# A change to a kernel

A Trainium2 kernel in raw Bass. Each change is traced through the code before it is run; then its result is given, and at the end why.

## The inputs

From the reference program:

~~~python
kernel_name = 'mk_xattn_ffn_d1_seqx_r4_f50d2b'
~~~

The reference program's inputs, by name, type and shape:

~~~text
x: float32 [8, 256, 512]
ctx_2048: float32 [8, 256, 512]
mask_Bx1x2048_fk1: float32 [8, 1, 512]
L0_xattn_Wq: float32 [256, 256]
L0_xattn_bq: float32 [256]
L0_xattn_Wk: float32 [256, 256]
L0_xattn_bk: float32 [256]
L0_xattn_Wv: float32 [256, 256]
L0_xattn_bv: float32 [256]
L0_ffn_gate_w: float32 [8, 512]
L0_ffn_w1: float32 [8, 704, 512]
L0_ffn_w2: float32 [8, 512, 352]
~~~

## The kernel

This version passes the check below. Parts that the changes do not touch are left out, as marked.

~~~python
from contextlib import ExitStack
import numpy as np
import concourse.bass as bass
from concourse import mybir
F32 = mybir.dt.float32
BF16 = mybir.dt.bfloat16
U32 = mybir.dt.uint32
I32 = mybir.dt.int32
ALU = mybir.AluOpType
ACT = mybir.ActivationFunctionType
X = mybir.AxisListType.X
B, C, T = 8, 256, 512
H, D = 16, 16
P = 128
UNITS = B * C // P
UH = P // D
NEG = 1.0e6
SCALE = 1.0 / float(np.sqrt(D))
EPS = 1e-5
E, I = 8, 352
# ... lines 21 to 26 left out
BIAS_ROW = D * len(PAIRS)
MAX_ROW = BIAS_ROW + 1
GROUP = 32
RAW_ROWS = BIAS_ROW + 1
ALL_ROWS = MAX_ROW + 3
# ... lines 32 to 34 left out
WRING = 3
ICHUNKS = [(0, 128), (128, 128), (256, 96)]
# ... lines 37 to 43 stand in the diff
    return 0 <= n < UNITS
def half(n):
    return n % 2
# ... lines 47 to 52 left out
class Count:
    def __init__(self, sem, events, step=1):
        self.sem, self.step, self.no = sem, step, {}
        if callable(events):
            events = [(n, name) for n in range(FIRST, LAST + 1) for name in events(n)]
        for event in events:
            self.no[event] = len(self.no) + 1
    def at(self, n, name, back=0):
        no = self.no.get((n, name))
        return None if no is None or no <= back else (no - back) * self.step
# ... lines 63 to 78 stand in the diff
        max_ = [(n, ("max", m)) for m in pairs_of(n, s)]
        ev += max_[:1]
        if s == 7 and has(n - 2):
            ev.append((n, "ranks"))
# ... lines 83 to 95 stand in the diff
    return [(s, j) for s in range(8) for j in range(4)] if has(n) else []
def build(nc, x, ctxt, mask, maskc, maskd, wq, wk, wv, bq, bk, bv, gate, w1, w2, ident, ut, iotas, out):
    top = ExitStack()
    with top:
        def dram(name, shape, dt):
            return nc.dram_tensor(name, shape, dt, kind="Internal").ap()
        stack_d = dram("stack_d", [2, 2, len(PAIRS), D, UH, T], BF16)
        mf_d = dram("mf_d", [2, T], F32)
        mrow_d = dram("mrow_d", [B, 2, 4, T], BF16)
        pv_d = dram("pv_d", [2, 2, 4, 32, T], F32)
        recip_d = dram("recip_d", [2, UH, T], F32)
# ... lines 107 to 111 left out
        idf = ksb("idf", [P, P], F32)
# ... lines 113 to 120 left out
        def load_expert(eng, e, chunk):
            at = (e % WRING) * WN
            if chunk < 4:
                o = at + chunk * 2 * I
                eng.dma_start(wring[:, o:o + 2 * I], w1[e, chunk * P:chunk * P + P, :]
# ... lines 126 to 135 left out
        experts(nc, load_expert, wring, weights_in, out, routed_d, idf, tab, ends, pairi)
def attention(nc, load_expert, x, ctxt, mask, maskc, maskd, wq, wk, wv, bq, bk, bv, gate, ident, ut, iotas,
              out, stack_d, mf_d, mrow_d, pv_d, recip_d, routed_d, idf, counts, io, tab, ends, pairi, pad):
    st = ExitStack()
    with st:
        def sb(name, shape, dt=F32):
            return st.enter_context(nc.sbuf_tensor(name, shape, dt))
        def sem(name):
            return st.enter_context(nc.semaphore(name))
        upper = sb("upper", [P, P], BF16)
# ... lines 146 to 161 left out
        qkf = sb("qkf", [P, 2, 2, T])
        rest = sb("rest", [P, 2, T])
        parts = sb("parts", [P, 2, 3, T], BF16)
        qk = [sb(f"qk{i}", [P, 2, UH, T], BF16) for i in range(2)]
        qs, ks = ([t[:, side] for t in qk] for side in range(2))
        vp = [sb(f"vp{i}", [P, 4, UH, 32]) for i in range(2)]
# ... lines 168 to 175 stand in the diff
        rb = sb("rb", [P, T])
        xr = sb("xr", [P, T])
# ... lines 178 to 190 left out
        vt = sb("vt", [P, 4, P])
        utf = sb("utf", [P, P])
        before = sb("before", [P, E], BF16)
        first = sb("first", [1, E], BF16)
        junk = sb("junk", [P, 2, E])
        f = sb("f", [P, 6, E])
# ... lines 197 to 203 stand in the diff
        posf = sb("posf", [P, 2])
        pos = sb("pos", [P, 2, 2], U32)
        tiles = [st.enter_context(nc.psum_tensor(f"tile{i}", [P, 2, T], F32)) for i in range(NSLOT)]
        sc = [st.enter_context(nc.psum_tensor(f"sc{i}", [P, T], F32)) for i in range(NSC)]
        pvb = st.enter_context(nc.psum_tensor("pvb", [P, T], F32))
# ... lines 209 to 212 left out
        const_loaded = sem("const_loaded")
        const_made = sem("const_made")
        mask_made = sem("mask_made")
        mf_kept = sem("mf_kept")
        qf_in = sem("qf_in")
# ... lines 218 to 221 left out
        def of(ahead, *names):
            return lambda n: list(names) if has(n + ahead) else []
        ready = Count(sem("tile_ready"), TILES)
        drained = Count(sem("tile_drained"), [t for t in TILES if t[1] != "xT"])
        xt_out = Count(sem("xt_out"), of(-2, "xT"))
        scored = Count(sem("scored"), step_events)
        exped = Count(sem("exped"), step_events)
        pved = Count(sem("pved"), of(0, *range(8)))
        pv_out = Count(sem("pv_out"), of(0, 0, 1))
        pv_kept = [Count(sem(f"pv_kept{g}"), of(0, "g"), 16) for g in range(2)]
        x_in = [Count(sem(f"x_in{h}"), lambda n, h=h: ["x"] if has(n + 5) and half(n + 5) == h else [], 16)
                for h in range(2)]
        ctx_in = Count(sem("ctx_in"), lambda n: ["c"] if half(n) and has(n + 3) else [], 32)
        stats = Count(sem("stats"), of(5, "s", "a"))
        rstd = Count(sem("rstd"), of(5, "eps", "pow"))
        normed = Count(sem("normed"), of(5, "n"))
        split = [Count(sem(f"split{side}"), of(3 - side, 0, 1, 2, 3)) for side in range(2)]
# ... lines 239 to 246 stand in the diff
        post_in = Count(sem("post_in"), of(-1, "p"), 32)
        rb_in = Count(sem("rb_in"), of(-1, "rb"), 16)
        post = Count(sem("post"), of(-1, "mul", "x1"))
        x1_kept = Count(sem("x1_kept"), of(-2, "x"), 16)
        stats2 = Count(sem("stats2"), of(-2, "s", "a"))
        rstd2 = Count(sem("rstd2"), of(-2, "eps", "pow"))
        normed2 = Count(sem("normed2"), of(-2, 0, 1))
        choice = Count(sem("choice"), of(-2, "v8", "i8", "i8f", "sel", "selb"))
        gate_exp = Count(sem("gate_exp"), of(-2, "e"))
        place = Count(sem("place"), of(-2, "p0", "pos"))
        summed = Count(sem("summed"), of(-3, "s"))
        counted = sem("counted")
        weight = Count(sem("weight"), of(-3, "t", "ex1", "w0", "w1"))
        routed = Count(sem("routed"), of(-3, 0, 1), 16)
# ... lines 261 to 267 left out
        const = ((idf[:, :], ident),
                 (wv_s[:, :, :], wv.rearrange("(c p) o -> p c o", p=P)),
                 (bv_s[:, :], bv.rearrange("(o c) -> o c", o=1).broadcast_to([P, C])),
                 (mc[:, :, :], maskc),
                 (utf[:, :], ut),
                 (gate_s[:, :, :], gate.rearrange("(c p) e -> p c e", p=P)),
                 (md[:, :, :], maskd))
        CONST = 16 * len(const)
        MADE = 6
# ... lines 277 to 284 stand in the diff
                w = u + 3
                rows_ = slice(batch(w) * C, batch(w) * C + C)
                if (due := ready.at(u - 1, "v")) is not None:
                    sp.wait_ge(ready.sem, due)
                if (due := drained.at(u - 3, "k")) is not None:
                    sp.wait_ge(drained.sem, due)
                sp.dma_start(cin[:, parity(w)], ctxt[rows_, :].rearrange("(c p) t -> p c t", p=P)
                             ).then_inc(ctx_in.sem, 16)
                sp.dma_start(mb[:, parity(w), :], mask[batch(w):batch(w) + 1, :].broadcast_to([P, T])
                             ).then_inc(ctx_in.sem, 16)
            def load_x(u):
                w = u + 5
                if (due := normed.at(u - 2, "n")) is not None:
                    sp.wait_ge(normed.sem, due)
                sp.dma_start(xin[:, half(w), :], x[rows(w), :]).then_inc(x_in[half(w)].sem, 16)
            def stack(w, g):
                if (due := scored.at(w - 2, (4 * g + 3, 3))) is not None:
                    sp.wait_ge(scored.sem, due)
                heads = slice(4 * g, 4 * g + 4)
                sp.dma_start(qk[half(w)][0:BIAS_ROW, :, heads, :],
                             stack_d[half(w), :, :, :, heads, :].rearrange("s i d h t -> (i d) s h t")
                             ).then_inc(stacked[g].sem, 16)
                sp.dma_start(qk[half(w)][BIAS_ROW:BIAS_ROW + 1, :, heads, :],
                             mrow_d[batch(w):batch(w) + 1]).then_inc(stacked[g].sem, 16)
            def keep_split(u, side):
                w = u + 3 - side
                if (due := stacked[1].at(w - 3, "g")) is not None:
                    sp.wait_ge(stacked[1].sem, due)
                sp.wait_ge(split[side].sem, split[side].at(u, 3))
                for first, n, part in RUNS:
                    if side == 0:
                        src = parts[:, 0, part:part + 1, :].broadcast_to([P, n, T])
                    else:
                        src = parts[:, 1, 0:n, :]
                    sp.dma_start(stack_d[half(w), side, first:first + n].rearrange("i d h t -> (d h) i t"), src
                                 ).then_inc(split_kept[side].sem, 16)
            def store_product(u, g):
                sp.wait_ge(pv_out.sem, pv_out.at(u, g))
                if (due := den_in.at(u - 1, "d")) is not None:
                    sp.wait_ge(den_in.sem, due)
                if (due := post_in.at(u - 1, "p")) is not None:
# ... lines 326 to 332 left out
            def load_product(u):
# ... lines 334 to 337 left out
                if (due := rec_made.at(u - 1, "r")) is not None:
                    sp.wait_ge(rec_made.sem, due)
                sp.dma_start(den[:, :], product[:, D, :].rearrange("h (j t) -> h j t", t=32)
                              ).then_inc(den_in.sem, 16)
                if (due := post.at(u - 1, "x1")) is not None:
                    sp.wait_ge(post.sem, due)
                sp.dma_start(num[:, :], product[:, 0:D, :]).then_inc(post_in.sem, 16)
# ... lines 345 to 349 left out
            def load_recip(u):
                sp.wait_ge(rec_kept.sem, rec_kept.at(u, "k"))
                if (due := post.at(u - 1, "mul")) is not None:
# ... lines 353 to 365 stand in the diff
                if u and has(u + 1):
                    stack(u + 1, 1)
                if half(u) and has(u + 3):
                    load_ctx(u)
                if has(u + 5):
                    load_x(u)
                for n in (2 * u - 2, 2 * u - 1):
                    if 0 <= n < WRING * CHUNKS:
# ... lines 374 to 387 stand in the diff
                    sp.wait_ge(split_kept[0].sem, split_kept[0].at(u - 1, "k"))
                    sp.wait_ge(split_kept[1].sem, split_kept[1].at(u, "k"))
# ... lines 390 to 392 left out
                if has(u - 1):
                    load_recip(u)
# ... lines 395 to 401 stand in the diff
                                 ).then_inc(padded, 16)
                sp.dma_start(out[TOKENS:TOKENS + P, :], pad[:, 0:T]).then_inc(padded, 16)
            load_x(-5)
            load_x(-4)
            load_ctx(-3)
            sp.wait_ge(mask_made, 2)
            sp.dma_start(mf_d[:, :], mf[:, :, :]).then_inc(mf_kept, 16)
# ... lines 409 to 418 stand in the diff
                             ).then_inc(mrow_kept, 16)
            keep_split(-3, 0)
            keep_split(-2, 1)
# ... lines 422 to 424 left out
            sp.wait_ge(split_kept[1].sem, split_kept[1].at(-2, "k"))
            stack(0, 0)
# ... lines 427 to 441 stand in the diff
                    sp.wait_ge(const_made, MADE)
# ... lines 443 to 452 left out
        def _(pool):
            def ones_of(h):
                pool.memset(ks[h][96:128, :, :], 1.0).then_inc(ones_made, 1)
                pool.wait_ge(ones_made, 2 * h + 1)
                pool.memset(vp[h][:, :, :, D:], 1.0).then_inc(ones_made, 1)
                pool.wait_ge(ones_made, 2 * h + 2)
            def values_out(u):
                w = u + 1
                pool.wait_ge(const_loaded, CONST)
                pool.wait_ge(drained.sem, drained.at(u, "v"))
                if (due := pved.at(u - 1, 7)) is not None:
                    pool.wait_ge(pved.sem, due)
                pool.tensor_tensor(vp[half(w)][:, :, :, 0:D],
                                   vt[:, :, :].rearrange("p c (h d) -> p c h d", d=D),
                                   mc[:, batch(w), :].rearrange("p (c a b) -> p c a b", a=1, b=1)
                                   .broadcast_to([P, 4, UH, D]), ALU.mult).then_inc(vmade.sem, 1)
            def scatter(u):
                v = u - 3
                pool.wait_ge(const_made, MADE)
                pool.wait_ge(ready.sem, ready.at(u - 1, "ranks"))
                pool.tensor_tensor(before[:, :], before[:, :], selb[:, :], ALU.add).then_inc(summed.sem, 1)
                pool.tensor_copy(xa[:, half(v), :, T + 1:T + 2],
                                 io[:, 80 + v:81 + v].rearrange("p (a o) -> p a o", a=1)
                                 .broadcast_to([P, 2, 1])).then_inc(weight.sem, 1)
# ... lines 477 to 493 left out
            def batch_rstd(u):
                at = ln[:, half(u + 5), :]
                pool.wait_ge(stats.sem, stats.at(u, "a"))
                pool.tensor_scalar(at[:, 9:10], at[:, 7:8], EPS, None, ALU.add).then_inc(rstd.sem, 1)
                pool.wait_ge(rstd.sem, rstd.at(u, "eps"))
                pool.tensor_tensor(at[:, 8:9], at[:, 9:10], io[:, 1:2], ALU.pow).then_inc(rstd.sem, 1)
# ... lines 500 to 504 left out
            def part(u, side):
                w = u + 3 - side
                src = qkf[:, half(w), side, :]
                done = split[side]
                at = u - side
                pool.wait_ge(drained.sem, drained.at(at, "qk"[side]))
                if (due := split_kept[side].at(u - 1, "k")) is not None:
# ... lines 512 to 522 left out
            def residual(u):
# ... lines 524 to 528 left out
                if (due := x1_kept.at(u - 1, "x")) is not None:
                    pool.wait_ge(x1_kept.sem, due)
                if (due := normed2.at(u - 1, 1)) is not None:
# ... lines 532 to 535 left out
            batch_rstd(-5)
            batch_rstd(-4)
# ... lines 538 to 553 stand in the diff
                    values_out(u)
                if has(u - 3):
                    scatter(u)
                if has(u + 5):
                    batch_rstd(u)
                if has(u + 3):
                    part(u, 0)
# ... lines 561 to 564 left out
        def _(act):
            def product_out(u, g):
                act.wait_ge(pved.sem, pved.at(u, 4 * g + 3))
                if (due := pv_kept[g].at(u - 1, "g")) is not None:
                    act.wait_ge(pv_kept[g].sem, due)
                nc.scalar.activation(ov[:, g, :], pvb[:, :], ACT.Copy).then_inc(pv_out.sem, 1)
            def transposed_out(u):
                act.wait_ge(ready.sem, ready.at(u, "xT"))
                if (due := drained.at(u - 1, "logits")) is not None:
                    act.wait_ge(drained.sem, due)
                nc.scalar.activation(xt[:, :, :], tiles[TILE_NO[u, "xT"] % NSLOT][:, 0, :]
                                     .rearrange("p (c o) -> p c o", c=4), ACT.Copy).then_inc(xt_out.sem, 1)
            def gate_weight(u):
                act.wait_ge(choice.sem, choice.at(u, "v8"))
                if (due := weight.at(u, "w1")) is not None:
# ... lines 580 to 582 left out
            def unit(u):
                for s in range(8):
                    for j in range(4):
                        if has(u):
                            act.wait_ge(scored.sem, scored.at(u, (s, j)))
                            if j == 0 and (due := pved.at(u, s, back=2)) is not None:
                                act.wait_ge(pved.sem, due)
                            nc.scalar.activation(pr[s % 2][:, j, :], sc[(32 * u + 4 * s + j) % NSC][:, :],
# ... lines 591 to 599 left out
            for dst, src, loaded in early:
# ... lines 601 to 607 stand in the diff
        @block.vector
        def _(dve):
            def batch_stats(u, step):
                w = u + 5
                if not has(w):
                    return
                at = ln[:, half(w), :]
                if step == 0:
                    dve.wait_ge(x_in[half(w)].sem, x_in[half(w)].at(u, "x"))
                    if (due := normed.at(u - 2, "n")) is not None:
                        dve.wait_ge(normed.sem, due)
                    dve.bn_stats(at[:, 0:6], xin[:, half(w), :]).then_inc(stats.sem, 1)
                if step == 1:
                    dve.wait_ge(stats.sem, stats.at(u, "s"))
                    dve.bn_aggr(at[:, 6:8], at[:, 0:6]).then_inc(stats.sem, 1)
            def normalize(u):
                w = u + 5
                if not has(w):
                    return
                at = ln[:, half(w), :]
                dve.wait_ge(rstd.sem, rstd.at(u, "pow"))
                if (due := ready.at(w - 7 + half(w + 1), "q")) is not None:
                    dve.wait_ge(ready.sem, due)
                dve.tensor_scalar(xh[:, parity(w), half(w), :], xin[:, half(w), :], at[:, 6:7], at[:, 8:9],
                                  ALU.subtract, ALU.mult).then_inc(normed.sem, 1)
            def token_normalize(u, j):
                v = u - 2
                if not has(v):
                    return
                dve.wait_ge(rstd2.sem, rstd2.at(u, "pow"))
                if j == 0 and (due := routed.at(u - 1, 1)) is not None:
                    dve.wait_ge(routed.sem, due)
                dve.tensor_scalar(xa[:, half(v), j, 0:T], x1[:, half(v), :], l2[:, 6:7], l2[:, 8:9],
                                  ALU.subtract, ALU.mult).then_inc(normed2.sem, 1)
            def token_stats(u, step):
                v = u - 2
                if not has(v):
                    return
                if step == 0:
                    dve.wait_ge(post.sem, post.at(u - 1, "x1"))
                    if (due := normed2.at(u - 1, 1)) is not None:
                        dve.wait_ge(normed2.sem, due)
                    dve.bn_stats(l2[:, 0:6], x1[:, half(v), :]).then_inc(stats2.sem, 1)
                if step == 1:
                    dve.wait_ge(stats2.sem, stats2.at(u, "s"))
                    dve.bn_aggr(l2[:, 6:8], l2[:, 0:6]).then_inc(stats2.sem, 1)
            def reciprocals(u, step):
# ... lines 655 to 659 left out
                if step == 1:
                    dve.wait_ge(rec_made.sem, rec_made.at(u, "r"))
                    if (due := rec_kept.at(u - 1, "k")) is not None:
# ... lines 663 to 665 left out
            def tile_of(u, name):
                dve.wait_ge(ready.sem, ready.at(u, name))
                return tiles[TILE_NO[u, name] % NSLOT]
            def maximum(u, j):
# ... lines 670 to 696 stand in the diff
                    return
                if step == 0:
                    dve.tensor_copy(lg[:, :], tile_of(u, "logits")[:, 0, 0:E]).then_inc(drained.sem, 1)
                if step == 1:
                    dve.wait_ge(drained.sem, drained.at(u, "logits"))
                    if (due := gate_exp.at(u - 1, "e")) is not None:
# ... lines 703 to 710 left out
                if step == 4:
                    dve.wait_ge(choice.sem, choice.at(u, "i8f"))
                    dve.tensor_tensor(sel[:, :, :], io[:, 8:16].rearrange("p (a e) -> p a e", a=1)
                                      .broadcast_to([P, 2, E]),
                                      i8f[:, 0:2].rearrange("p (j o) -> p j o", o=1).broadcast_to([P, 2, E]),
                                      ALU.is_equal).then_inc(choice.sem, 1)
                if step == 5:
                    dve.wait_ge(choice.sem, choice.at(u, "sel"))
                    if (due := summed.at(u, "s")) is not None:
                        dve.wait_ge(summed.sem, due)
                    dve.tensor_tensor(selb[:, :], sel[:, 0, :], sel[:, 1, :], ALU.add).then_inc(choice.sem, 1)
            def rows_of(u, step):
# ... lines 723 to 725 left out
                if step == 0:
                    t = tile_of(u, "ranks")
                    for j in range(2):
                        dve.scalar_tensor_tensor(out=junk[:, j, :], in0=sel[:, j, :], scalar=1.0,
                                                 in1=t[:, 0, 0:E], op0=ALU.mult, op1=ALU.mult,
                                                 accum_out=posf[:, j:j + 1]
                                                 ).then_inc((place, drained)[j].sem, 1)
                if step == 1:
                    dve.wait_ge(place.sem, place.at(u, "p0"))
                    dve.wait_ge(drained.sem, drained.at(u, "ranks"))
                    if (due := routed.at(u - 1, 1)) is not None:
                        dve.wait_ge(routed.sem, due)
                    dve.tensor_copy(pos[:, half(v), :], posf[:, :]).then_inc(place.sem, 1)
            def projection_out(u, side):
                w = u + 3
                if not has(w):
                    return
                t = tile_of(u, "qk"[side])
                dve.wait_ge(ctx_in.sem, ctx_in.at(w - 3 - half(w), "c"))
                if (due := split[side].at(u - 2 + side, 1)) is not None:
                    dve.wait_ge(split[side].sem, due)
                dve.scalar_tensor_tensor(
                    out=qkf[:, half(w), side, :], in0=t[:, 0, :],
                    scalar=bqk[:, side, half(w):half(w) + 1], in1=mb[:, parity(w), :],
                    op0=ALU.add, op1=ALU.mult).then_inc(drained.sem, 1)
            def values_out(u):
                w = u + 1
                if not has(w):
                    return
                t = tile_of(u, "v")
                if (due := vmade.at(u - 1, "v")) is not None:
                    dve.wait_ge(vmade.sem, due)
                dve.tensor_tensor(vt[:, :, :], t[:, 0, :].rearrange("p (c o) -> p c o", c=4),
# ... lines 759 to 803 stand in the diff
                at_ = [0]
# ... lines 805 to 820 left out
                num_n = io[0:1, 32:32 + NT].rearrange("p (n o) -> p n o", o=1).broadcast_to(nt_e)
# ... lines 822 to 825 left out
                do(dve.tensor_tensor(g0, g2, f[0:1, CUM:CUM + 1, :].broadcast_to(nt_e), ALU.is_ge))
                do(dve.tensor_tensor(g1, g0, f[0:1, SEG:SEG + 1, :].broadcast_to(nt_e), ALU.mult))
# ... lines 828 to 844 left out
            def key_parts(u):
                w = u + 2
                src = qkf[:, half(w), 1, :]
                dve.wait_ge(drained.sem, drained.at(u - 1, "k"))
# ... lines 849 to 858 left out
            dve.memset(pad[:, 0:T + 1], 0.0).then_inc(const_made, 1)
            dve.memset(ones[:, :], 1.0).then_inc(const_made, 1)
            dve.memset(before[:, :], 0.0).then_inc(const_made, 1)
            for u in (-5, -4):
                batch_stats(u, 0)
                batch_stats(u, 1)
            normalize(-5)
            normalize(-4)
            dve.wait_ge(io_in, 16)
            dve.tensor_copy(first[:, :], io[0:1, 16:24]).then_inc(const_made, 1)
            dve.tensor_scalar(pad[:, T + 1:T + 2], io[:, 0:1], float(TOKENS), None, ALU.add
                              ).then_inc(const_made, 1)
# ... lines 871 to 875 left out
            projection_out(-3, 0)
            dve.wait_ge(wk_in, 32)
            projection_out(-3, 1)
            dve.tensor_copy(mrow[:, 0, :], mall[:, :]).then_inc(mask_made, 1)
            dve.tensor_scalar(mrow[:, 1, :], mall[:, :], 1.0, NEG / SCALE, ALU.subtract, ALU.mult
                              ).then_inc(mask_made, 1)
# ... lines 882 to 910 stand in the diff
            dve.tensor_copy(counts[:, :], tiles[0][:, 0, 0:E]).then_inc(counted, 1)
# ... lines 912 to 914 left out
        def _(pe):
            def slot(u, name):
                i = TILE_NO[u, name]
                if i >= NSLOT:
                    last = TILES[i - NSLOT]
                    if last[1] == "xT":
                        pe.wait_ge(xt_out.sem, xt_out.at(*last))
                    else:
                        pe.wait_ge(drained.sem, drained.at(*last))
                return tiles[i % NSLOT]
            def scores(u, s, j):
                g, c = s // 4, s % 4
                h = 4 * g + j
# ... lines 928 to 934 stand in the diff
                                 ks[half(u)][0:ALL_ROWS, h, c * P:c * P + P],
                                 qs[half(u)][0:ALL_ROWS, h, :], start=True, stop=True
                                 ).then_inc(scored.sem, 1)
# ... lines 938 to 944 stand in the diff
                    last = nc.tensor.matmul(t[:, i, :], qs[half(w)][0:RAW_ROWS, h, c * P:c * P + P],
                                            ks[half(w)][0:RAW_ROWS, h, :], start=True, stop=True)
# ... lines 947 to 958 stand in the diff
                if s == 0:
                    pe.wait_ge(vmade.sem, vmade.at(u - 1, "v"))
                    if (due := pv_out.at(u - 1, 1)) is not None:
# ... lines 962 to 965 left out
                for i in range(4):
                    last = nc.tensor.matmul(pvb[32 * i:32 * i + 32, :], vp[half(u)][:, c, 4 * g + i, :],
                                            pr[s % 2][:, i, :], start=(c == 0), stop=(c == 3))
                last.then_inc(pved.sem, 1)
            def project(u, side):
                w = u + 3
                if not has(w):
                    return
                t = slot(u, "qk"[side])
                if side == 0:
                    pe.wait_ge(normed.sem, normed.at(w - 4 - half(w), "n"))
                else:
                    pe.wait_ge(ctx_in.sem, ctx_in.at(w - 3 - half(w), "c"))
                weight, source = ((wq_s, xh), (wk_s, cin))[side]
                for c in range(2):
                    last = nc.tensor.matmul(t[:, 0, :], weight[:, c, half(w) * P:half(w) * P + P],
                                            source[:, parity(w), c, :], start=(c == 0), stop=(c == 1))
                last.then_inc(ready.sem, 1)
            def values(u):
                w = u + 1
                if not has(w):
                    return
                t = slot(u, "v")
                for s in range(4):
                    for c in range(2):
                        last = nc.tensor.matmul(t[:, 0, s * P:s * P + P],
                                                cin[:, parity(w), c, s * P:s * P + P],
                                                wv_s[:, c, half(w) * P:half(w) * P + P],
                                                start=(c == 0), stop=(c == 1))
                last.then_inc(ready.sem, 1)
            def transpose_tokens(u):
# ... lines 997 to 999 left out
                t = slot(u, "xT")
                for c in range(4):
                    last = nc.tensor.transpose(t[:, 0, c * P:c * P + P],
                                               xa[:, half(u), 0, c * P:c * P + P], idf[:, :])
                last.then_inc(ready.sem, 1)
            def logits(u):
# ... lines 1006 to 1008 left out
                t = slot(u, "logits")
                for c in range(4):
                    last = nc.tensor.matmul(t[:, 0, 0:E], xt[:, c, :], gate_s[:, c, :],
                                            start=(c == 0), stop=(c == 3))
                last.then_inc(ready.sem, 1)
            def ranks(u):
# ... lines 1015 to 1017 left out
                t = slot(u, "ranks")
                if (due := summed.at(u, "s")) is not None:
                    pe.wait_ge(summed.sem, due)
                nc.tensor.matmul(t[:, 0, 0:E], ones[0:1, :], first[:, :], start=True, stop=False)
# ... lines 1022 to 1033 stand in the diff
                    if has(u):
                        scores(u, s, 0)
                        scores(u, s, 1)
                    for m in todo[:1]:
                        raw_scores(u, m)
# ... lines 1039 to 1045 left out
                    if s == 7:
                        ranks(u)
# ... lines 1048 to 1056 stand in the diff
                        project(u, 0)
                    if s == 4:
                        transpose_tokens(u)
# ... lines 1060 to 1066 stand in the diff
            project(-3, 0)
            pe.wait_ge(wk_in, 32)
# ... lines 1069 to 1088 stand in the diff
            pe.wait_ge(drained.sem, drained.total())
            nc.tensor.matmul(tiles[0][:, 0, 0:E], ones[:, :], before[:, :], start=True, stop=True).then_inc(counted, 1)
def experts(nc, load_expert, wring, weights_in, out, routed_d, idf, tab, ends, pairi):
    st = ExitStack()
    with st:
        def sb(name, shape, dt=F32):
            return st.enter_context(nc.sbuf_tensor(name, shape, dt))
        def sem(name):
            return st.enter_context(nc.semaphore(name))
# ... lines 1098 to 1101 left out
        at = sb("at", [P, len(ICHUNKS), P])
# ... lines 1103 to 1149 left out
        def _(dve):
# ... lines 1151 to 1195 left out
            last = last_tile(dve)
# ... lines 1197 to 1232 left out
        def _(pe):
            count = pairs(pe)
            def transpose_rows(n, k):
# ... lines 1236 to 1238 left out
                for c in range(4):
                    last = nc.tensor.transpose(xtp[:, c * P:c * P + P], xl[:, k, c * P:c * P + P], idf[:, :])
                last.then_inc(xt_ready, 1)
            def project(k, off, dst, o, done):
                for c in range(4):
                    last = nc.tensor.matmul(dst[:, 0:I], xt[k][:, c, :],
                                            wring[:, bass.ds(off + (c * 2 * I + o), I)],
                                            start=(c == 0), stop=(c == 3))
                last.then_inc(done, 1)
# ... lines 1248 to 1256 left out
            def transpose_act(n, k):
# ... lines 1258 to 1260 left out
                for c, (o, w) in enumerate(ICHUNKS):
                    last = nc.tensor.transpose(atp[0:w, c * P:c * P + P], ac[:, k, o:o + w], idf[:, :])
                last.then_inc(at_ready, 1)
            def down(n, k):
# ... lines 1265 to 1268 left out
                for c, (o, w) in enumerate(ICHUNKS):
                    last = nc.tensor.matmul(dp[:, :], at[0:w, c, :], wring[0:w, bass.ds(off + (W1N + c * T), T)],
                                            start=(c == 0), stop=(c == len(ICHUNKS) - 1))
                last.then_inc(down_done, 1)
# ... lines 1273 to 1284 left out
            last = last_tile(pe)
# ... lines 1286 to 1325 left out
~~~

## The check

Each version is built for the chip and then run in the instruction-level simulator with its race detector on. The run must end, and the outputs must be finite and agree with the reference within bounds. A version can fail by a data race, a semaphore race, a deadlock, NaN or inf, wrong values, a read of memory that it has not written, or a refusal by the build. The simulator fills memory that was never written with NaN and refuses most reads of bytes that still belong to an earlier tile.

## Change 1, to the kernel above

~~~diff
--- before.py
+++ after.py
@@ -37,7 +37,7 @@
 FIRST, LAST = -5, UNITS + 2
 CHUNKS = 6
 NPAIR = 16
-LEAD = 4
+LAG = 4
 NSLOT = 2
 NSC = 3
 def has(n):
@@ -63,16 +63,16 @@
     def total(self):
         return self.step * len(self.no)
 def pairs_of(n, s):
-    first = LEAD + 2 * s
-    if first < NPAIR:
-        return [first, first + 1] if has(n + 1) else []
-    return [first - NPAIR, first - NPAIR + 1] if has(n + 2) else []
+    first = 2 * s - LAG
+    if first < 0:
+        return [first + NPAIR, first + NPAIR + 1] if has(n) else []
+    return [first, first + 1] if has(n + 1) else []
 def unit_of(n, m):
-    return n + 1 if m >= LEAD else n + 2
+    return n if m >= NPAIR - LAG else n + 1
 def fillers(n, s):
     return ((["v"] if s == 1 and has(n + 1) else []) + (["q"] if s == 3 and has(n + 3) else [])
             + (["xT"] if s == 4 and has(n - 2) else []) + (["logits"] if s == 5 and has(n - 2) else [])
-            + (["maxT"] if s == 6 and has(n + 1) else []) + (["k"] if s == 7 and has(n + 3) else []))
+            + ([("maxT", 1)] if s == 2 and has(n) else []) + ([("maxT", 0)] if s == 6 and has(n + 1) else []) + (["k"] if s == 7 and has(n + 3) else []))
 def tile_events(n):
     ev = []
     for s in range(8):
@@ -83,13 +83,12 @@
         ev += max_[1:]
         ev += [(n, name) for name in fillers(n, s)]
         if n == 0 and s == 0:
+            ev.append((-1, "k"))
+        if n == 0 and s == 2:
             ev.append((-1, "q"))
-        if n == 0 and s == 2:
-            ev.append((-1, "k"))
     return ev
-FIRST_TILES = ([(-3, "q"), (-3, "k"), (-2, "q"), (-2, "k")] + [(-2, ("max", m)) for m in range(LEAD)]
-               + [(-1, ("max", m)) for m in range(LEAD, NPAIR)] + [(-1, "maxT"), (-1, ("max", 0)), (-1, ("max", 1)),
-               (-1, "v"), (-1, ("max", 2)), (-1, ("max", 3))])
+FIRST_TILES = ([(-3, "q"), (-3, "k"), (-2, "q"), (-2, "k")] + [(-1, ("max", m)) for m in range(8)]
+               + [(-1, "v"), (-1, ("maxT", 0))] + [(-1, ("max", m)) for m in range(8, NPAIR - LAG)])
 TILES = FIRST_TILES + [tile for n in range(LAST + 1) for tile in tile_events(n)]
 TILE_NO = {tile: i for i, tile in enumerate(TILES)}
 def step_events(n):
@@ -168,8 +167,8 @@
         pr = [sb(f"pr{i}", [P, 4, T]) for i in range(2)]
         ov = sb("ov", [P, 2, T])
         mx = sb("mx", [P, 2, 32])
-        mxr = sb("mxr", [32, P])
-        mxt = sb("mxt", [32, 3, P], BF16)
+        mxr = sb("mxr", [16, P])
+        mxt = sb("mxt", [16, 3, P], BF16)
         den = sb("den", [P, 32])
         rec = sb("rec", [P, 2, 32])
         num = sb("num", [P, T])
@@ -197,7 +196,7 @@
         fi = sb("fi", [P, 2, E], I32)
         padrow = sb("padrow", [1, E], I32)
         ge = sb("ge", [1, 3, NT * E])
-        qf = pr[0][:, :, :].rearrange("p (g s) t -> p g s t", g=2)
+        qf = pr[0][:, 0:2, :]
         mf = ge[:, :, :].rearrange("o a b -> o (a b)")[:, 0:2 * T].rearrange("o (s t) -> o s t", s=2)
         tf = sb("tf", [1, 8, NT])
         pairf = sb("pairf", [1, 2])
@@ -239,8 +238,8 @@
         split_kept = [Count(sem(f"split_kept{side}"), of(3 - side, "k"), 3 * 16) for side in range(2)]
         stacked = [Count(sem(f"stacked{g}"), of(2 - g, "g"), 32) for g in range(2)]
         vmade = Count(sem("vmade"), of(1, "v"))
-        maxsplit = Count(sem("maxsplit"), of(1, "p0", "p1", "p2"))
-        maxrows = Count(sem("maxrows"), of(1, "m"), 48)
+        maxsplit = Count(sem("maxsplit"), lambda n: [(g, i) for g in (1, 0) if has(n + 1 - g) for i in range(3)])
+        maxrows = Count(sem("maxrows"), lambda n: [g for g in (1, 0) if has(n + 1 - g)], 48)
         den_in = Count(sem("den_in"), of(-1, "d"), 16)
         rec_made = Count(sem("rec_made"), of(-1, "r", "m"))
         rec_kept = Count(sem("rec_kept"), of(-1, "k"), 16)
@@ -277,8 +276,8 @@
         def heads_in(eng, heads):
             eng.wait_ge(drained.sem, drained.at(-3, "k"))
             for h in heads:
-                at = GROUP * (h % 4)
-                eng.dma_start(qf[at:at + D, h // 4, :, :], qkf[h::UH, 0, :, :]).then_inc(qf_in, 16)
+                at = GROUP * h
+                eng.dma_start(qf[at:at + D, :, :], qkf[h::UH, 0, :, :]).then_inc(qf_in, 16)
         @block.sync
         def _(sp):
             def load_ctx(u):
@@ -353,13 +352,13 @@
                     sp.wait_ge(post.sem, due)
                 sp.dma_start(rb[:, :], recip_d[half(u - 1)].rearrange("h (o t) -> h o t", o=1)
                               .broadcast_to([UH, D, T])).then_inc(rb_in.sem, 16)
-            def keep_maxima(u):
-                w = u + 1
-                sp.wait_ge(maxsplit.sem, maxsplit.at(u, "p2"))
-                if (due := scored.at(u - 1, (7, 3))) is not None:
+            def keep_maxima(u, g):
+                w = u + 1 - g
+                sp.wait_ge(maxsplit.sem, maxsplit.at(u, (g, 2)))
+                if (due := scored.at(w - 2, (4 * g + 3, 3))) is not None:
                     sp.wait_ge(scored.sem, due)
                 for i in range(3):
-                    sp.dma_start(qs[half(w)][MAX_ROW + i:MAX_ROW + i + 1, :, :]
+                    sp.dma_start(qs[half(w)][MAX_ROW + i:MAX_ROW + i + 1, 4 * g:4 * g + 4, :]
                                  .rearrange("o h (c t) -> o (h c) t", t=P), mxt[:, i, :]
                                  ).then_inc(maxrows.sem, 16)
             def unit(u):
@@ -374,14 +373,17 @@
                         load_expert(sp, n // CHUNKS, n % CHUNKS)
                 if has(u - 1):
                     store_product(u - 1, 1)
-                if u == 0:
-                    keep_split(-1, 0)
                 if has(u + 2):
                     keep_split(u, 1)
+                if u == 0:
+                    keep_maxima(0, 1)
+                    keep_split(-1, 0)
                 if has(u - 1):
                     load_product(u)
                 if has(u - 2):
                     store_x1(u)
+                if u and has(u):
+                    keep_maxima(u, 1)
                 if has(u - 1):
                     store_recip(u)
                 if has(u + 2):
@@ -395,7 +397,7 @@
                 if has(u + 3):
                     keep_split(u, 0)
                 if has(u + 1):
-                    keep_maxima(u)
+                    keep_maxima(u, 0)
             def pads():
                 for i in range(4):
                     sp.dma_start(routed_d[E * CAP + i * P:E * CAP + (i + 1) * P, :], pad[:, :]
@@ -409,10 +411,9 @@
             load_x(-3)
             load_x(-2)
             sp.wait_ge(mf_kept, 16)
-            for g in range(2):
-                sp.dma_start(qf[D::GROUP, g, :, :], mf_d.rearrange("(o s) t -> o s t", o=1).broadcast_to([4, 2, T])
-                             ).then_inc(qf_in, 16)
-            heads_in(sp, range(4))
+            sp.dma_start(qf[D::GROUP, :, :], mf_d.rearrange("(o s) t -> o s t", o=1).broadcast_to([4, 2, T])
+                         ).then_inc(qf_in, 16)
+            heads_in(sp, range(2))
             sp.wait_ge(mask_made, 4)
             for side in range(2):
                 sp.dma_start(mrow_d[:, side], mrow[:, side:side + 1, :].broadcast_to([B, 4, T])
@@ -427,15 +428,15 @@
             stack(0, 1)
             keep_split(-2, 0)
             load_ctx(-1)
-            load_x(-1)
             keep_split(-1, 1)
+            keep_maxima(-1, 0)
             sp.wait_ge(ones_made, 3)
             sp.wait_ge(split_kept[0].sem, split_kept[0].at(-2, "k"))
             sp.wait_ge(split_kept[1].sem, split_kept[1].at(-1, "k"))
             for g in range(2):
                 sp.wait_ge(stacked[g].sem, stacked[g].at(g - 2, "g"))
                 stack(1, g)
-            keep_maxima(-1)
+            load_x(-1)
             for u in range(LAST + 1):
                 unit(u)
                 if u == 1:
@@ -538,16 +539,17 @@
             pool.wait_ge(normed.sem, normed.at(-4, "n"))
             ones_of(1)
             part(-3, 0)
-            batch_rstd(-3)
-            batch_rstd(-2)
             part(-2, 0)
             part(-1, 1)
             values_out(-1)
-            batch_rstd(-1)
-            part(-1, 0)
+            batch_rstd(-3)
+            batch_rstd(-2)
             for u in range(LAST + 1):
                 if has(u + 2):
                     part(u, 1)
+                if u == 0:
+                    part(-1, 0)
+                    batch_rstd(-1)
                 if has(u - 2):
                     token_rstd(u)
                 if has(u + 1):
@@ -601,7 +603,7 @@
                 act.dma_start(dst, src).then_inc(loaded, 16)
             for dst, src in const:
                 act.dma_start(dst, src).then_inc(const_loaded, 16)
-            heads_in(act, range(4, 8))
+            heads_in(act, range(2, 4))
             act.wait_ge(const_made, MADE)
             for u in range(FIRST, LAST + 1):
                 unit(u)
@@ -670,27 +672,28 @@
                 w = unit_of(u, j)
                 if not has(w):
                     return
-                if j == 0 and (due := ready.at(u - 1, "maxT")) is not None:
+                if j == 0 and (due := ready.at(u - 1, ("maxT", 1))) is not None:
                     dve.wait_ge(ready.sem, due)
                 t = tile_of(u, ("max", j))
                 cols = mx[:, half(w), 2 * j:2 * j + 2]
-                if w == 0:
-                    at = 4 * (4 * (j // 8) + 2 - 2 * (j % 2)) + j % 8 // 2
+                if w == 0 and j < 8:
+                    at = 4 * (2 - 2 * (j % 2)) + j // 2
                     cols = mx[:, 0, at:at + 5:4]
                 dve.tensor_reduce(cols, t[:, :, :], X, ALU.max, negate=True
                                   ).then_inc(drained.sem, 1)
-            def split_maxima(u):
-                if not has(u + 1):
-                    return
-                t = tile_of(u, "maxT")[0:32, 0, 0:P]
-                if (due := maxrows.at(u - 1, "m")) is not None:
+            def split_maxima(u, g):
+                w = u + 1 - g
+                if not has(w):
+                    return
+                t = tile_of(u, ("maxT", g))[0:16, 0, 0:P]
+                if (due := maxrows.at(u - 1 + g, 1 - g)) is not None:
                     dve.wait_ge(maxrows.sem, due)
                 dve.tensor_copy(mxt[:, 0, :], t).then_inc(maxsplit.sem, 1)
-                dve.wait_ge(maxsplit.sem, maxsplit.at(u, "p0"))
+                dve.wait_ge(maxsplit.sem, maxsplit.at(u, (g, 0)))
                 dve.tensor_tensor(mxr[:, :], t, mxt[:, 0, :], ALU.subtract).then_inc(drained.sem, 1)
-                dve.wait_ge(drained.sem, drained.at(u, "maxT"))
+                dve.wait_ge(drained.sem, drained.at(u, ("maxT", g)))
                 dve.tensor_copy(mxt[:, 1, :], mxr[:, :]).then_inc(maxsplit.sem, 1)
-                dve.wait_ge(maxsplit.sem, maxsplit.at(u, "p1"))
+                dve.wait_ge(maxsplit.sem, maxsplit.at(u, (g, 1)))
                 dve.tensor_tensor(mxt[:, 2, :], mxr[:, :], mxt[:, 1, :], ALU.subtract).then_inc(maxsplit.sem, 1)
             def choose(u, step):
                 if not has(u - 2):
@@ -759,45 +762,49 @@
                                   bv_s[:, half(w) * P:half(w) * P + P].rearrange("p (a o) -> p a o", a=1)
                                   .broadcast_to([P, 4, P]), ALU.add).then_inc(drained.sem, 1)
             def unit(u):
-                maximum(u, 4)
-                maximum(u, 5)
+                maximum(u, 12)
+                maximum(u, 13)
+                if u == 0:
+                    projection_out(-1, 1)
+                    batch_stats(-1, 0)
+                    batch_stats(-1, 1)
+                maximum(u, 14)
+                token_stats(u, 0)
+                maximum(u, 15)
+                token_stats(u, 1)
+                values_out(u)
+                maximum(u, 0)
+                token_normalize(u, 0)
+                maximum(u, 1)
+                token_normalize(u, 1)
+                split_maxima(u, 1)
                 if u == 0:
                     projection_out(-1, 0)
-                maximum(u, 6)
-                token_stats(u, 0)
-                maximum(u, 7)
-                token_stats(u, 1)
-                values_out(u)
-                maximum(u, 8)
-                token_normalize(u, 0)
-                maximum(u, 9)
-                token_normalize(u, 1)
-                if u == 0:
-                    projection_out(-1, 1)
-                maximum(u, 10)
+                    normalize(-1)
+                maximum(u, 2)
                 batch_stats(u, 0)
                 reciprocals(u, 0)
-                maximum(u, 11)
+                maximum(u, 3)
                 batch_stats(u, 1)
                 reciprocals(u, 1)
                 projection_out(u, 0)
-                maximum(u, 12)
-                maximum(u, 13)
-                maximum(u, 14)
+                maximum(u, 4)
+                maximum(u, 5)
+                maximum(u, 6)
                 normalize(u)
-                maximum(u, 15)
+                maximum(u, 7)
                 choose(u, 0)
                 choose(u, 1)
                 choose(u, 2)
                 choose(u, 3)
-                maximum(u, 0)
+                maximum(u, 8)
                 choose(u, 4)
-                maximum(u, 1)
+                maximum(u, 9)
                 choose(u, 5)
-                split_maxima(u)
-                maximum(u, 2)
+                split_maxima(u, 0)
+                maximum(u, 10)
                 rows_of(u, 0)
-                maximum(u, 3)
+                maximum(u, 11)
                 rows_of(u, 1)
                 projection_out(u, 1)
             def plan_tiles():
@@ -882,29 +889,22 @@
             key_parts(-2)
             projection_out(-2, 0)
             projection_out(-2, 1)
-            for j in range(LEAD):
-                maximum(-2, j)
+            for j in range(4):
+                maximum(-1, j)
+            dve.wait_ge(const_loaded, CONST)
+            dve.tensor_copy(upper[:, :], utf[:, :]).then_inc(const_made, 1)
+            dve.wait_ge(const_made, MADE)
+            for j in range(4, 8):
+                maximum(-1, j)
+            split_maxima(-1, 0)
+            values_out(-1)
+            for j in range(8, NPAIR - LAG):
+                maximum(-1, j)
             for u in (-3, -2):
                 batch_stats(u, 0)
                 batch_stats(u, 1)
-            dve.wait_ge(const_loaded, CONST)
-            dve.tensor_copy(upper[:, :], utf[:, :]).then_inc(const_made, 1)
-            dve.wait_ge(const_made, MADE)
-            for j in range(LEAD, 8):
-                maximum(-1, j)
             normalize(-3)
             normalize(-2)
-            for j in range(8, NPAIR):
-                maximum(-1, j)
-            split_maxima(-1)
-            maximum(-1, 0)
-            maximum(-1, 1)
-            values_out(-1)
-            maximum(-1, 2)
-            maximum(-1, 3)
-            batch_stats(-1, 0)
-            batch_stats(-1, 1)
-            normalize(-1)
             for u in range(LAST + 1):
                 unit(u)
             dve.wait_ge(counted, 1)
@@ -928,7 +928,9 @@
                 if u == 0 and c == 0 and j == 0:
                     pe.wait_ge(stacked[g].sem, stacked[g].at(g - 2, "g"))
                 if s == 0 and j == 0:
-                    pe.wait_ge(maxrows.sem, maxrows.at(u - 1, "m"))
+                    pe.wait_ge(maxrows.sem, maxrows.at(u - 1, 0))
+                if s == 4 and j == 0:
+                    pe.wait_ge(maxrows.sem, maxrows.at(u, 1))
                 if (due := exped.at(u, (s, j), back=NSC)) is not None:
                     pe.wait_ge(exped.sem, due)
                 nc.tensor.matmul(sc[(32 * u + 4 * s + j) % NSC][:, :],
@@ -938,7 +940,7 @@
             def raw_scores(u, m):
                 w = unit_of(u, m)
                 if m % 8 == 0:
-                    pe.wait_ge(stacked[m // 8].sem, stacked[m // 8].at(u, "g"))
+                    pe.wait_ge(stacked[m // 8].sem, stacked[m // 8].at(w - 2 + m // 8, "g"))
                 t = slot(u, ("max", m))
                 for i in range(2):
                     h, c = (2 * m + i) // 4, (2 * m + i) % 4
@@ -947,12 +949,11 @@
                 last.then_inc(ready.sem, 1)
             def first_raw(u, m):
                 t = slot(u, ("max", m))
-                g, c, j = m // 8, m % 8 // 2, 2 - 2 * (m % 2)
+                c, j = m // 2, 2 - 2 * (m % 2)
                 for i in range(2):
                     at = GROUP * (j + i)
-                    both = qf[at:at + D + 1, g, :, :]
-                    last = nc.tensor.matmul(t[:, i, :], both[:, 0, c * P:c * P + P], both[:, 1, :],
-                                            start=True, stop=True)
+                    last = nc.tensor.matmul(t[:, i, :], qf[at:at + D + 1, 0, c * P:c * P + P],
+                                            qf[at:at + D + 1, 1, :], start=True, stop=True)
                 last.then_inc(ready.sem, 1)
             def product(u, s):
                 g, c = s // 4, s % 4
@@ -1022,12 +1023,14 @@
                 nc.tensor.matmul(t[:, 0, 0:E], upper[:, :], selb[:, :], start=False, stop=False)
                 nc.tensor.matmul(t[:, 0, 0:E], ones[:, :], before[:, :], start=False, stop=True
                                  ).then_inc(ready.sem, 1)
-            def transpose_maxima(u):
-                if not has(u + 1):
-                    return
-                pe.wait_ge(drained.sem, drained.at(u, ("max", NPAIR - 1)))
-                t = slot(u, "maxT")
-                nc.tensor.transpose(t[0:32, 0, 0:P], mx[:, half(u + 1), :], idf[:, :]).then_inc(ready.sem, 1)
+            def transpose_maxima(u, g):
+                w = u + 1 - g
+                if not has(w):
+                    return
+                pe.wait_ge(drained.sem, drained.at(u, ("max", 8 * g + 7)))
+                t = slot(u, ("maxT", g))
+                nc.tensor.transpose(t[0:16, 0, 0:P], mx[:, half(w), 16 * g:16 * g + 16], idf[:, :]
+                                    ).then_inc(ready.sem, 1)
             def unit(u):
                 for s in range(8):
                     todo = pairs_of(u, s)
@@ -1048,9 +1051,11 @@
                     for m in todo[1:]:
                         raw_scores(u, m)
                     if u == 0 and s == 0:
+                        project(-1, 1)
+                    if s == 2:
+                        transpose_maxima(u, 1)
+                    if u == 0 and s == 2:
                         project(-1, 0)
-                    if u == 0 and s == 2:
-                        project(-1, 1)
                     if s == 1:
                         values(u)
                     if s == 3:
@@ -1060,7 +1065,7 @@
                     if s == 5:
                         logits(u)
                     if s == 6:
-                        transpose_maxima(u)
+                        transpose_maxima(u, 0)
                     if s == 7:
                         project(u, 1)
             pe.wait_ge(wq_in, 32)
@@ -1069,20 +1074,16 @@
             project(-3, 1)
             project(-2, 0)
             project(-2, 1)
-            pe.wait_ge(qf_in, 10 * 16)
-            for m in range(LEAD):
-                first_raw(-2, m)
-            for m in range(LEAD, NPAIR):
+            pe.wait_ge(qf_in, 5 * 16)
+            for m in range(8):
                 first_raw(-1, m)
             pe.wait_ge(const_loaded, CONST)
+            values(-1)
             pe.wait_ge(const_made, MADE)
             pe.wait_ge(ones_made, 4)
-            transpose_maxima(-1)
-            raw_scores(-1, 0)
-            raw_scores(-1, 1)
-            values(-1)
-            raw_scores(-1, 2)
-            raw_scores(-1, 3)
+            transpose_maxima(-1, 0)
+            for m in range(8, NPAIR - LAG):
+                raw_scores(-1, m)
             for u in range(LAST + 1):
                 unit(u)
             pe.wait_ge(summed.sem, summed.total())
~~~

### Trace

1. Hunks, in order:
- `LEAD` becomes `LAG = 4`; `pairs_of` and `unit_of` now run pairs 12..15 of unit n in steps 0 and 1, and pairs 0..11 of unit n+1 in steps 2 to 7.
- `fillers`: one `maxT` becomes `("maxT",1)` at s=2 and `("maxT",0)` at s=6. `tile_events` swaps (-1,"q") and (-1,"k") at n=0.
- `FIRST_TILES`: a new order over the two `tiles` slots and the semaphores `ready` and `drained`.
- `mxr` and `mxt` shrink to 16 partitions; `qf` becomes `pr[0][:, 0:2, :]`.
- `maxsplit` and `maxrows` gain events per g. `heads_in` has four heads and `qf_in` five DMAs.
- SP: `keep_maxima(u, g)`, plus reordered preamble and unit. Pool: `batch_rstd` and `part(-1,0)` move. ACT: `range(2, 4)`.
- DVE: `maximum`, `split_maxima(u, g)`, `unit` and the preamble.
- PE: waits on `maxrows` and `stacked`, `first_raw`, `transpose_maxima(u, g)`, `unit` and the preamble.

2. `pairs_of`. n=0, s=0: first=-4 gives [12,13], and `unit_of` gives w=0. s=1 gives [14,15]. s=2 gives [0,1] with w=1; s=7 gives [10,11] with w=1. At n=15, s=2 needs has(16), so the list is empty. Each unit's 16 pairs are produced once: 0..11 for w=0 come from the preamble. This closes.

3. `qf`. Writers: SP issues one row DMA and heads 0 and 1, ACT issues heads 2 and 3. That is 5 DMAs, matching `pe.wait_ge(qf_in, 5 * 16)`. Partitions are 32h..32h+15, plus 16, 48, 80 and 112 for the mask row. `first_raw` reads at:at+17, all written. For m=0, j=2, heads 2 and 3, c=0; `maximum` stores at 4*2+0=8 with step 4, so columns 8 and 12. Head 3 chunk 0 is column 12. This closes. `pr[0]` is written by ACT only after `scored` of unit 0, which PE issues after the `first_raw` matmuls; the Trainium skill's TensorE page states that matmuls start and complete in program order.

4. `stacked`. `raw_scores(-1, 8)`: w=0, waits `stacked[1].at(-1,"g")` = 32, which is `stack(0,1)`. `raw_scores(0, 0)`: w=1, waits `stacked[0].at(-1)` = 64, which is `stack(1,0)`. `raw_scores(0, 8)`: w=1, waits `stacked[1].at(0)` = 64. Middle trip u=7, m=8: w=8, event 7, issued by `stack(8,1)` in SP unit 7. These close.

5. Tile order in the preamble: do PE, DVE and `TILES` agree? `FIRST_TILES` numbers are q,k,q,k = indices 0..3, max 0..7 = 4..11, (-1,"v") = 12, (-1,("maxT",0)) = 13, max 8..11 = 14..17. PE issues `first_raw` 0..7, `values(-1)`, `transpose_maxima(-1, 0)`, then `raw_scores` 8..11. PE agrees.

6. DVE preamble: four `projection_out`, `maximum(-1, 0..7)`, then
`split_maxima(-1, 0)`
`values_out(-1)`.
DVE handles maxT before v, while `TILES` has v before maxT. Does that matter? `drained` is built from `TILES` without xT, so `drained.at(-1,"v")` = 13 and `drained.at(-1,("maxT",0))` = 14. The increments DVE has made on entry to `split_maxima(-1, 0)` are 4 projections plus 8 maxima = 12.

7. Inside `split_maxima(-1, 0)`. `tile_of` waits `ready` = 14. PE's slot for index 12 needs index 10 drained (11), and the slot for index 13 needs index 11 drained (12), so both are granted and `ready` reaches 14. `maxrows.at(-2, 1)` is None. `mxt[:, 0, :]` is copied. The subtract increments `drained` to 13. Then
`dve.wait_ge(drained.sem, drained.at(u, ("maxT", g)))`
waits for 14. The fourteenth increment is that of `values_out(-1)` (`ALU.add).then_inc(drained.sem, 1)`), which sits behind this wait on the same queue. Nobody else increments `drained` in the printed lines: `heads_in`, Pool and PE only wait on it. `key_parts(-2)` shows a wait on it; its left-out lines would have to increment it for the count to differ, and the event list holds no event for that. DVE stops for ever.

8. Consequences for the others. PE's slot for index 14 waits `drained.at(-1,"v")` = 13, met by the subtract, so `max 8` is written over the undrained v tile. The next slot needs `drained` 14 and PE stops. SP's `keep_maxima(-1, 0)` waits `maxsplit.at(-1,(0,2))` = 3, while DVE has made 1; SP stops. Everything downstream halts.

9. Does Pool meet something earlier? `values_out(-1)` waits `drained.at(u, "v")` = 13, met by the subtract, and then reads `vt`, which DVE has not written. Those bytes hold NaN in the simulator, so a NaN could reach `vp`. This follows from the same misorder. Pool gets there if the left-out parts of `part(-1, 1)` finish, and whether such a read is reported before the stall is not settled by the printed lines.

10. `split_maxima` in the main loop, independently: `maxrows.at(u - 1 + g, 1 - g)`. Events are (-1,0)=48, (0,1)=96, (0,0)=144. For u=0, g=1 it asks for `at(0, 0)` = 144. Those increments come from `keep_maxima(0, 0)`, which waits `maxsplit.at(0,(0,2))`, made by `split_maxima(0, 0)`, later on DVE. That is a second certain cycle. For g=0 it asks for `at(u-1, 1)`, the older event, so the copy into `mxt` would not be held by the DMA of (u,1) that still reads it: a possible race, but never reached.

11. Remaining places. In `unit` the orders agree: s=1 is max 14, max 15, v; s=2 is max 0, max 1, maxT 1, (-1,"q"); s=6 is max 8, max 9, maxT 0; s=7 is max 10, ranks, max 11, k. The transpose output `t[0:16, 0, 0:P]` from 16 columns of `mx` matches `mxt` at [16, 128]: 4 heads × 4 chunks, which equals `(h c)` in `keep_maxima`. The PE waits `maxrows.at(u-1, 0)` at s=0 and `maxrows.at(u, 1)` at s=4 fit the heads. Shapes shrink, so nothing there suggests a refusal.

12. Weighing: two self-waits on DVE are certain on every schedule. The first is in the preamble, `drained` 13 against 14; the second is at unit 0, `maxrows` 48 against 144. The early Pool read of `vt` is the only rival for what is reported first. The forecast is a hang.

Verdict before the run: it deadlocks (chance of passing: 2 in 100).

### Result

The version read memory that it had not written, or went out of bounds.

~~~text
RuntimeError: Attempt to read data for sbuf tensor vt (id: 62) accessed memory that's uninitialized
~~~

## Trying a fix

Steps 6, 7 and 9 found it: `drained` 13 came from the subtract of `split_maxima(-1, 0)`, so Pool read `vt` unwritten. The DVE calls must follow `TILES`. Step 10's second cycle needs the preceding `maxrows` event, `(u - g, 1 - g)`.

~~~diff
--- before.py
+++ after.py
@@ -687,5 +687,5 @@
                     return
                 t = tile_of(u, ("maxT", g))[0:16, 0, 0:P]
-                if (due := maxrows.at(u - 1 + g, 1 - g)) is not None:
+                if (due := maxrows.at(u - g, 1 - g)) is not None:
                     dve.wait_ge(maxrows.sem, due)
                 dve.tensor_copy(mxt[:, 0, :], t).then_inc(maxsplit.sem, 1)
@@ -897,6 +897,6 @@
             for j in range(4, 8):
                 maximum(-1, j)
+            values_out(-1)
             split_maxima(-1, 0)
-            values_out(-1)
             for j in range(8, NPAIR - LAG):
                 maximum(-1, j)
~~~

`values_out(-1)` now makes `drained` 13 and the subtract 14, as `TILES` counts them. At unit 0 the two splits wait for `maxrows` 48 and 96, both issued earlier on SP, and the copy into `mxt` follows the DMAs that read it. No count or space total changes. The remaining risk is a cycle or race through left-out waits, now that PE step 4 depends on SP's `keep_maxima(u, 1)`; the printed orders close. Chance of passing: 78 in 100.

The patched version passed the check.

The run confirms the two hunks together; neither was tested alone, and the patched version was not run on a chip. The patch cures the fault: at count 13 `vt` is written, and DVE's next wait, for 14, is met by its own subtract. Nothing of the change is given up. For g=0 the new `maxrows` wait only names order that PE's waits already gave. The printed lines show no further place to mend.

## Why change 1 failed

The deciding rule comes from the code: `Count` numbers events in the order of the list it is given, which for `drained` is `TILES` without xT, so a count means an event only if the increments come in that order. Before the change, `FIRST_TILES` and the DVE preamble agreed: maxT, two maxima, then v. That agreement protected Pool's read.

The wait in `split_maxima` has a rule of its own: a write into a reused buffer must be ordered after its last reader, by its own wait or by others, and must never wait for an event that its own queue makes possible only later. Before the change `maxrows.at(u - 1, "m")` kept it.

A chip would be harmed too: Pool's premature read takes whatever `vt` holds, and DVE never passes its wait (not run).

The trace in hindsight. Steps 6 to 9 reached the cause, but step 12 ranked its consequences wrongly. Step 9 left open whether the `vt` read comes before the stall. Pool's printed waits before `values_out(-1)` need only early projections, normalizations, constants and split stores, none behind DVE's wait for 14. DVE's stall therefore does not hold Pool back, and a hang is final only once no engine can proceed. By the printed lines the illegal read had to come first. Step 9 also let a NaN perhaps reach `vp`, while the stated check fails a version for the read of unwritten memory itself, as it did here.

Step 10 was right about the cycle but wrong about a possible race on `mxt` for g=0. PE's `pe.wait_ge(maxrows.sem, maxrows.at(u, 1))` at s=4 precedes `transpose_maxima(u, 0)` at s=6, whose `ready` increment DVE awaits. The DMAs of (u,1) are thereby finished before the copy into `mxt`, in the patched version as well.

To carry over. When a change reorders events that share one counted semaphore, compare the incrementing engine's program order with the event list. If they differ, follow every other engine that the early increment releases before forecasting the hang, because its premature read can be reported first.
